# A change to a kernel

A Trainium2 kernel in raw Bass. Each change is traced through the code before it is run; then its result is given, and at the end why.

## The inputs

From the reference program:

~~~python
kernel_name = 'mk_xattn_seq_d4_seqx_r8_5ddb6a'
~~~

The reference program's inputs, by name, type and shape:

~~~text
x: float32 [16, 128, 256]
ctx_2048: float32 [16, 128, 256]
mask_BxS2_ik0: int32 [16, 128]
mask_1x1xSxS2_fc1: float32 [1, 1, 128, 128]
mask_Bx1xSxS2_ff1: float32 [16, 1, 128, 128]
L0_xattn_Wq: float32 [128, 128]
L0_xattn_Wk: float32 [128, 128]
L0_xattn_Wv: float32 [128, 128]
L0_xattn_Wo: float32 [128, 128]
L0_xattn_ln_q_g: float32 [128]
L0_xattn_ln_q_b: float32 [128]
L0_xattn_ln_kv_g: float32 [128]
L0_xattn_ln_kv_b: float32 [128]
L0_xattn_ffn_ln_g: float32 [128]
L0_xattn_ffn_ln_b: float32 [128]
L0_xattn_W1: float32 [128, 256]
L0_xattn_b1: float32 [256]
L0_xattn_W2: float32 [256, 128]
L0_xattn_b2: float32 [128]
L1_xattn_q_w: float32 [256, 256]
L1_xattn_q_b: float32 [256]
L1_xattn_kv_w: float32 [256, 512]
L1_xattn_kv_b: float32 [512]
L1_xattn_out_w: float32 [256, 256]
L1_xattn_out_b: float32 [256]
L1_xattn_postnorm_w: float32 [256]
L1_xattn_mlp_w1: float32 [256, 1024]
L1_xattn_mlp_b1: float32 [1024]
L1_xattn_mlp_w2: float32 [1024, 256]
L1_xattn_mlp_b2: float32 [256]
L2_xattn_ln1_scale: float32 [256]
L2_xattn_ln1_offset: float32 [256]
L2_xattn_wq1: float32 [256, 2048]
L2_xattn_bq1: float32 [2048]
L2_xattn_wk1: float32 [256, 2048]
L2_xattn_bk1: float32 [2048]
L2_xattn_wv1: float32 [256, 2048]
L2_xattn_bv1: float32 [2048]
L2_xattn_wo1: float32 [2048, 256]
L2_xattn_bo1: float32 [256]
L2_xattn_bias_k1: float32 [1, 1, 16, 128]
L2_xattn_bias_v1: float32 [1, 1, 16, 128]
L2_xattn_ln2_scale: float32 [256]
L2_xattn_ln2_offset: float32 [256]
L2_xattn_wq2: float32 [256, 2048]
L2_xattn_bq2: float32 [2048]
L2_xattn_wk2: float32 [256, 2048]
L2_xattn_bk2: float32 [2048]
L2_xattn_wv2: float32 [256, 2048]
L2_xattn_bv2: float32 [2048]
L2_xattn_wo2: float32 [2048, 256]
L2_xattn_bo2: float32 [256]
L2_xattn_bias_k2: float32 [1, 1, 16, 128]
L2_xattn_bias_v2: float32 [1, 1, 16, 128]
L2_xattn_ln_mlp_scale: float32 [256]
L2_xattn_ln_mlp_offset: float32 [256]
L2_xattn_w_fc1: float32 [256, 1024]
L2_xattn_b_fc1: float32 [1024]
L2_xattn_w_fc2: float32 [1024, 256]
L2_xattn_b_fc2: float32 [256]
L3_xattn_ln1_s: float32 [256]
L3_xattn_ln1_b: float32 [256]
L3_xattn_w_qkv: float32 [256, 768]
L3_xattn_b_qkv: float32 [768]
L3_xattn_w_ao: float32 [256, 256]
L3_xattn_b_ao: float32 [256]
L3_xattn_ln2_s: float32 [256]
L3_xattn_ln2_b: float32 [256]
L3_xattn_w_q: float32 [256, 256]
L3_xattn_b_q: float32 [256]
L3_xattn_w_kv: float32 [256, 512]
L3_xattn_b_kv: float32 [512]
L3_xattn_w_co: float32 [256, 256]
L3_xattn_b_co: float32 [256]
L3_xattn_ln3_s: float32 [256]
L3_xattn_ln3_b: float32 [256]
L3_xattn_w1: float32 [256, 1024]
L3_xattn_b1: float32 [1024]
L3_xattn_w2: float32 [1024, 256]
L3_xattn_b2: float32 [256]
~~~

## The kernel

This version passes the check below. Parts that the changes do not touch are left out, as marked.

~~~python
from contextlib import ExitStack
import numpy as np
import concourse.bass as bass
from concourse import mybir
F32 = mybir.dt.float32
F32R = mybir.dt.float32r
BF16 = mybir.dt.bfloat16
I32 = mybir.dt.int32
ALU = mybir.AluOpType
ACT = mybir.ActivationFunctionType
AX = mybir.AxisListType.X
P = 128
B = 16
D = 256
S = 128
# ... lines 16 to 49 left out
def make_constants(pool, c):
    pool.memset(c.ident[:, :], 0.0).then_inc(c.made, 1)
# ... lines 52 to 59 left out
    for m in (c.ident, c.ident_bf):
# ... lines 61 to 67 left out
def inverse_root(pool, c, chain, at, value, out, eps, n):
    small = c.epsilons[:, 0 if eps == 1e-5 else 1:1 if eps == 1e-5 else 2].unsqueeze(1).to_broadcast([P, n, 1])
    pool.tensor_tensor(out=out, in0=value, in1=small, op=ALU.add).then_inc(chain, 1)
    pool.wait_ge(chain, at + 1)
    return pool.tensor_tensor(out=out, in0=out, in1=c.minus_half[:, 0:n].unsqueeze(2), op=ALU.pow)
def product(pe, out, left, right, start, stop):
    for n, (a, b) in enumerate(((0, 0), (1, 0), (0, 1))):
        last = pe.matmul(out, left[a], right[b], start=(start and n == 0), stop=(stop and n == 2))
    return last
class Ahead1:
    def __init__(self, c, sb):
        self.c = c
        self.ctx_in = sb("ctx_in", [P, 2, B, S])
        self.mask_int = sb("mask_int", [P, B], I32)
        self.mask_col = sb("mask_col", [P, B])
        self.mask_row_int = sb("mask_row_int", [P, B, S], I32)
        self.mask_row = sb("mask_row", [P, B, S], BF16)
# ... lines 85 to 88 left out
    def fetch(self, sync, masks_loaded, ctx_loaded):
        c = self.c
        sync.dma_start(self.mask_int[:, :], c.dram["mask_T"]).then_inc(masks_loaded, 16)
        sync.dma_start(self.mask_row_int[:, :, :],
                       c.dram["mask"].rearrange("(a b) s -> a b s", a=1).to_broadcast([P, B, S])).then_inc(masks_loaded, 16)
        for g in range(4):
            for t in range(2):
                src = c.dram["ctx_T"][4 * g:4 * g + 4, t * P:(t + 1) * P, :].rearrange("b p s -> p b s")
                sync.dma_start(self.ctx_in[:, t, 4 * g:4 * g + 4, :], src).then_inc(ctx_loaded, 16)
        sync.wait_ge(ctx_loaded, 16 * 8)
    def make(self, pool, made):
# ... lines 100 to 105 left out
        pool.memset(self.V[:, :, :, :, 16:17], 1.0)
        for t in range(2):
            pool.tensor_tensor(out=self.q_bias[:, t, :], in0=self.q_scale[:, :],
                               in1=c.col("l1_q_b", t).to_broadcast([P, 2]), op=ALU.mult)
    def masks(self, dve, masks_loaded, n):
        if n == 0:
            dve.wait_ge(masks_loaded, 32)
            dve.tensor_scalar(out=self.mask_col[:, :], in0=self.mask_int[:, :], scalar1=0.0, scalar2=NEG,
                              op0=ALU.is_equal, op1=ALU.mult)
        dve.tensor_scalar(out=self.mask_row[:, 4 * n:4 * n + 4, :], in0=self.mask_row_int[:, 4 * n:4 * n + 4, :],
                          scalar1=0.0, scalar2=NEG, op0=ALU.is_equal, op1=ALU.mult)
class Ending0:
# ... lines 118 to 132 stand in the diff
    def untangle(self, pe):
        for qt, bank in enumerate((self.first, self.second)):
            for j in range(4):
                at = j % 2 * 2 * S + qt * P
                last = pe.transpose(bank[:, j * P:(j + 1) * P], self.c.slots0[:, j // 2, at:at + P], self.c.ident[:, :])
            last.then_inc(self.untangled, 1)
    def context_T(self, pe):
        pe.wait_ge(self.shared, 2)
# ... lines 141 to 171 stand in the diff
            dve.wait_ge(self.untangled, qt + 1)
            slot = bank[:, :].rearrange("p (j m n) -> p m j n", j=4, m=4)
            by_head = self.rden[:, qt, :, :].rearrange("p (m j) n -> p m j n", m=4)
            dve.reciprocal(by_head, slot[:, :, :, 8:9]).then_inc(self.rden_done, 1)
            dve.wait_ge(self.rden_done, qt + 1)
            dve.tensor_tensor(out=self.ctx_q[:, qt, :].rearrange("p (m j d) -> p m j d", m=4, j=4),
                              in0=slot[:, :, :, 0:8], in1=by_head.to_broadcast([P, 4, 4, 8]), op=ALU.mult)\
# ... lines 179 to 205 stand in the diff
    groups = 8
    with ExitStack() as ctx:
        def sb(n, shape, dt=F32):
            return ctx.enter_context(nc.sbuf_tensor(f"l0_mlp_{n}", shape, dt))
        sems, held = [], ExitStack()
        def sem(n):
            sems.append(held.enter_context(nc.semaphore(f"l0_mlp_{n}")))
            return sems[-1]
        w1, w2 = c.w["l0_w1"], c.w["l0_w2"]
        hT = sb("hT", [P, 2, 2, BANK])
        w1_parts = [sb(f"w1_{n}", [P, 2 * P], F32R) for n in ("high", "low")]
        n_parts = [sb(f"n_{n}", [P, 2, BANK], F32R) for n in ("high", "low")]
        psum = [ctx.enter_context(nc.psum_tensor(f"l0_mlp_psum{i}", [P, BANK], F32)) for i in range(8)]
# ... lines 219 to 224 left out
        ending = Ending0(c, sb, sem, psum[6:8])
        ctx.callback(hand_over, c, held, sems)
        block = ctx.enter_context(nc.Block())
        def tokens(g):
            return slice(g * BANK, (g + 1) * BANK)
# ... lines 230 to 233 left out
        def _(pe):
# ... lines 235 to 243 left out
            def down(g):
                if g >= 2:
                    pe.wait_ge(down_free, g - 1)
                for f in range(2):
                    pe.wait_ge(up_free, 2 * g + f + 1)
                    last = pe.matmul(down_banks[g % 2][:, :], w2[:, f, :], hT[:, g % 2, f, :],
                                     start=(f == 0), stop=(f == 1))
                last.then_inc(down_full, 1)
            up(0)
            ending.untangle(pe)
            for g in range(groups):
                if g + 1 < groups:
                    up(g + 1)
# ... lines 257 to 262 stand in the diff
                    ending.back(pe)
                if g == 4:
                    ending.renormed(pe)
        @block.scalar
        def _(act):
            act.activation(w1_parts[0][:, :], w1[:, 0, :], ACT.Copy).then_inc(w1_rounded, 1)
            for g in range(groups):
                for f in range(2):
                    act.wait_ge(up_full, 2 * g + f + 1)
                    if g >= 2 and f == 0:
                        act.wait_ge(down_full, g - 1)
                    act.activation(hT[:, g % 2, f, :], up_banks[(2 * g + f) % 4][:, :], ACT.Gelu,
# ... lines 275 to 280 stand in the diff
                    ending.norm(act)
        @block.gpsimd
        def _(pool):
            pool.wait_ge(w1_rounded, 1)
            pool.tensor_tensor(out=w1_parts[1][:, :], in0=w1[:, 0, :], in1=w1_parts[0][:, :].bitcast(F32),
                               op=ALU.subtract).then_inc(w1_ready, 1)
            c.ahead1.make(pool, ahead_made)
            ending.root(pool)
            clear_stale(pool, c)
        @block.vector
        def _(dve):
            def split(g):
                if g >= 2:
                    dve.wait_ge(up_full, 2 * (g - 2) + 2)
                if g == groups - 1:
                    dve.wait_ge(ending.normed, 1)
                high, low = (part[:, g % 2, :] for part in n_parts)
                dve.tensor_copy(high, c.nT_flat[:, tokens(g)]).then_inc(n_rounded, 1)
                dve.wait_ge(n_rounded, g + 1)
                dve.tensor_tensor(out=low, in0=c.nT_flat[:, tokens(g)], in1=high.bitcast(F32), op=ALU.subtract)\
# ... lines 301 to 308 left out
            ending.share(dve)
            for g in range(groups):
                if g + 2 < groups:
                    split(g + 2)
                if g == 4:
                    ending.scale(dve)
                add(g)
                if g == 1:
                    ending.add(dve)
                if g == 3:
                    ending.statistics(dve)
                if 1 <= g < 5:
                    c.ahead1.masks(dve, masks_loaded, g - 1)
class Order:
# ... lines 323 to 326 left out
    def run(self, stages):
        for stage, *at in self.steps:
            if stage in stages:
                stages[stage](*at)
# ... lines 331 to 337 left out
def order2():
# ... lines 339 to 342 left out
    steps = [("stats", 0), ("value_weights", 0), ("scaled", 0), ("heads", 0), ("value", 0, 0), ("stats", 1),
             ("normed", 0, 0), ("value", 0, 1), ("normed", 0, 1), ("key", 0), ("heads", 1), ("value", 0, 2), ("query", 0),
             ("biased", 0), ("heads", 2), ("heads", 3)]
    for p in range(STEPS2 + 6):
        def step(stage, behind):
            if 0 <= p - behind < STEPS2:
                steps.append((stage, p - behind))
# ... lines 350 to 370 left out
        steps.extend(("stats", n) for n, at in norm_at.items() if at == p)
    return Order(steps)
def attention2(c):
# ... lines 374 to 377 left out
    with ExitStack() as ctx:
        def sb(n, shape, dt=F32):
            return ctx.enter_context(nc.sbuf_tensor(f"l2_{n}", shape, dt))
        sems, held = [], ExitStack()
        def sem(n):
            sems.append(held.enter_context(nc.semaphore(f"l2_{n}")))
            return sems[-1]
# ... lines 385 to 392 left out
        stats = sb("stats", [P, 4, 6])
        mean_var = sb("mean_var", [P, 4, 2])
        rstd = sb("rstd", [P, 4, 1])
# ... lines 396 to 406 left out
        def bank(n, shape):
            return ctx.enter_context(nc.psum_tensor(f"l2_{n}_psum", shape, F32))
# ... lines 409 to 423 left out
        rstd_part, rstd_done = sem("rstd_part"), sem("rstd_done")
# ... lines 425 to 443 left out
        def batches(g):
            return slice(4 * g, 4 * g + 4)
# ... lines 446 to 457 left out
        def _(sync):
# ... lines 459 to 465 left out
            def load_rows(n):
                a, hg = n // 4 + 1, n % 4
                sync.dma_start(value_rows[:, n % 2, :, :],
                               c.dram[f"l2_rows{a}"][:, hg * BANK:(hg + 1) * BANK]
                               .rearrange("(a v) n -> a v n", a=1).to_broadcast([P, 2, BANK]))\
# ... lines 471 to 492 left out
        def _(pool):
# ... lines 494 to 497 left out
            def heads(j):
# ... lines 499 to 509 left out
                pool.tensor_tensor(out=high, in0=raw, in1=c.one[:, :].to_broadcast([P, 3 * D]), op=ALU.mult)\
# ... lines 511 to 513 left out
            def value_weights(n):
                i = n % 2
                high, low = value_tiles(n)
                if n:
# ... lines 518 to 520 left out
                    pool.tensor_tensor(out=high, in0=value_raw[:, :], in1=c.one[:, :].to_broadcast([P, 2 * BANK]),
# ... lines 522 to 531 left out
            def stats_root(n):
                pool.wait_ge(var_done, n + 1)
                inverse_root(pool, c, rstd_part, n, mean_var[:, :, 1:2], rstd[:, :, :], 1e-5, 4).then_inc(rstd_done, 1)
# ... lines 535 to 540 left out
            def biased(n):
                a, g = n // 4, n % 4
                x = c.x[:, batches(g), :]
                bias = c.row(f"l2_bo{a + 1}").unsqueeze(1).to_broadcast([P, 4, D])
                pool.wait_ge(xn_done, n + 1)
                pool.tensor_tensor(out=x, in0=x, in1=bias, op=ALU.add).then_inc(x_biased, 1)
            order.run({"biased": biased, "heads": heads, "value_weights": value_weights, "stats": stats_root, "normed": normed})
            clear_stale(pool, c)
        @block.tensor
        def _(pe):
# ... lines 551 to 590 left out
            def turn(s):
# ... lines 592 to 595 left out
                for i in range(4):
                    last = pe.transpose(t_bank[:, i * S:(i + 1) * S], probs[:, i, 0:S], c.ident[:, :])
# ... lines 598 to 621 left out
            def normed(n, t):
# ... lines 623 to 626 left out
                for i in range(4):
                    last = pe.transpose(t_bank[:, i * S:(i + 1) * S], xn[:, i, t * P:(t + 1) * P], c.ident[:, :])
# ... lines 629 to 633 left out
        def _(act):
            act.wait_ge(set_up, 2)
            def query(s):
# ... lines 637 to 639 left out
                act.activation(QT[:, :], q_bank[:, :], ACT.Identity,
                               bias=query_bias[:, layer(s), head(s):head(s) + 1], scale=scale).then_inc(q_free, 1)
            def key(s):
                act.activation(KT[:, :, S:W], vector("bias_k", s).unsqueeze(1).to_broadcast([P, 4, 1]), ACT.Copy)
                act.wait_ge(k_full, s + 1)
                act.activation(KT[:, :, 0:S], k_bank[:, :].rearrange("p (i k) -> p i k", i=4), ACT.Identity,
                               bias=vector("bk", s), scale=1.0).then_inc(k_free, 1)
            def context_high(s):
# ... lines 648 to 650 left out
                act.activation(context[0][:, :], c_bank[:, :], ACT.Identity, bias=vector("bias_v", s), scale=1.0)\
# ... lines 652 to 660 left out
            def normed(n, t):
# ... lines 662 to 666 left out
                act.activation(n_in[0][:, t, batches(g), :], full, ACT.Identity, bias=beta, scale=gamma)
                if n:
                    act.wait_ge(n_ready, 2 * (n - 1) + t + 1)
                act.activation(n_full[:, t, :], t_bank[:, :], ACT.Identity, bias=beta, scale=gamma).then_inc(t_free, 1)
            def heads(j):
                if j < FIRST_HEADS:
                    raw, high, _ = head_tiles(j)
                    act.wait_ge(heads_loaded[j % 2], 16 * (j // 2 + 1))
                    act.activation(high, raw, ACT.Copy).then_inc(first_head_high, 1)
            def value_weights(n):
                if n == 0:
                    high, _ = value_tiles(0)
                    act.wait_ge(values_loaded, 16)
                    act.activation(high, value_raw[:, :], ACT.Copy).then_inc(first_value_high, 1)
# ... lines 681 to 683 left out
        def _(dve):
            def stats_of(n):
# ... lines 686 to 688 left out
                for i in range(4):
                    last = dve.bn_stats(stats[:, i, :], c.x[:, 4 * g + i, :])
                last.then_inc(stats_done, 1)
                dve.wait_ge(stats_done, n + 1)
                for i in range(4):
                    last = dve.bn_aggr(mean_var[:, i, :], stats[:, i, :])
                last.then_inc(var_done, 1)
            def scaled(n):
# ... lines 697 to 700 left out
                for i in range(4):
                    last = dve.scalar_tensor_tensor(out=xn[:, i, :], in0=c.x[:, 4 * g + i, :],
                                                    scalar=mean_var[:, i, 0:1], in1=rstd[:, i, :].to_broadcast([P, D]),
# ... lines 704 to 734 left out
            def share(s):
# ... lines 736 to 738 left out
                dve.tensor_tensor(out=probs[:, :, 0:S], in0=probs[:, :, 0:S],
                                  in1=rden[:, :].unsqueeze(2).to_broadcast([P, 4, S]), op=ALU.mult)\
# ... lines 741 to 753 left out
            order.run({"heads": heads, "value_weights": value_weights,
                       "stats": stats_of, "scaled": scaled, "turn": turn, "score": maxima,
# ... lines 756 to 764 left out
AT0 = {
    "place": (-5.54,),
    "stats": (-3.23,),
# ... lines 768 to 788 left out
    "untangle": (0.49, 0.79),
    "share": (0.96, 1.3),
    "context_T": (1.14,),
    "turned_T": (1.4,),
    "out": (1.19,),
    "added": (1.65,),
    "back": (1.38,),
    "back_a": (1.9,),
    "stats_b": (2.48,),
    "root_b": (1.6,),
    "scaled_b": (2.79,),
    "renormed": (2.6,),
    "renormed_a": (3.09,),
# ... lines 802 to 812 stand in the diff
    return Order([step[1:] for step in sorted(steps, key=lambda step: step[0])])
def attention0(c):
    nc = c.nc
    order = order0()
    KEYS = 2 * P
    with ExitStack() as ctx:
        def sb(n, shape, dt=F32):
            return ctx.enter_context(nc.sbuf_tensor(f"l0_{n}", shape, dt))
        sems, held = [], ExitStack()
        def sem(n):
            sems.append(held.enter_context(nc.semaphore(f"l0_{n}")))
            return sems[-1]
        x_in = sb("x_in", [P, 4, 4, P])
        stats = sb("stats", [P, 4, 6])
        mean_var = sb("mean_var", [P, 2, 4, 2])
        rstd = sb("rstd", [P, 2, 4, 1])
        shift = sb("shift", [P, 2, 4, 1])
        xn = sb("xn", [P, 2, 4, P])
        tokens = c.tokens0
# ... lines 832 to 844 left out
        ctx_T = sb("ctx_T", [P, KEYS])
# ... lines 846 to 849 left out
        rn = sb("rn", [P, 2, P])
        banks = [ctx.enter_context(nc.psum_tensor(f"l0_psum{i}", [P, BANK], F32)) for i in range(8)]
        score_banks = banks[0:4]
        work = Ring(banks[4:8], [sem(f"work{i}_full") for i in range(4)], [sem(f"work{i}_free") for i in range(4)],
                    order.place("normed", "project", "value", "rows", "neg_T", "context", "untangle", "context_T", "out",
                                "back", "renormed"))
# ... lines 856 to 859 left out
        rstd_part, rstd_done, xn_done = sem("rstd_part"), sem("rstd_done"), sem("xn_done")
# ... lines 861 to 878 left out
        def _(sync):
            def load(u):
                if u >= 4:
                    sync.wait_ge(xn_done, u - 3)
                for half, name in enumerate(("x_T", "ctx_T")):
# ... lines 884 to 894 left out
            sync.dma_start(c.rows[:, :], c.dram["rows"].rearrange("(a n) -> a n", a=1).to_broadcast([P, N_ROWS]))\
                .then_inc(c.rest_loaded, 16)
            load_weights(sync, c, LAYER1_WEIGHTS, c.l1_loaded)
            for u in range(4, B):
# ... lines 899 to 901 left out
        def _(pool):
# ... lines 903 to 908 left out
            def root(u):
# ... lines 910 to 912 left out
                inverse_root(pool, c, rstd_part, u, mean_var[:, u % 2, :, 1:2], rstd[:, u % 2, :, :], 1e-5, 4)\
                    .then_inc(rstd_done, 1)
                pool.tensor_scalar(out=shift[:, u % 2, :, :], in0=mean_var[:, u % 2, :, 0:1], scalar1=-1.0, scalar2=None,
# ... lines 916 to 918 left out
                pool.tensor_tensor(out=shift[:, u % 2, :, :], in0=shift[:, u % 2, :, :], in1=rstd[:, u % 2, :, :],
                                   op=ALU.mult).then_inc(shift_done, 1)
            def make_blocks(u):
# ... lines 922 to 925 left out
                q = Q[:, u % 2, :].unsqueeze(1).to_broadcast(shape)
                own = c.halves(8).unsqueeze(2).to_broadcast(shape)
                pool.tensor_tensor(out=blocks[:, u % 2, :, :], in0=q, in1=own, op=ALU.mult).then_inc(blocks_done, 1)
            def round_blocks(u):
# ... lines 930 to 933 left out
                q = Q[:, u % 2, :].unsqueeze(1).to_broadcast(shape)
                own = c.halves(8).unsqueeze(2).to_broadcast(shape)
# ... lines 936 to 948 left out
            def root_b(u):
# ... lines 950 to 952 left out
                inverse_root(pool, c, rstd_b_part, u, mean_var_b[:, u % 2, :, 1:2], rstd_b[:, u % 2, :, :], 1e-5, 2)\
# ... lines 954 to 958 left out
        def _(pe):
# ... lines 960 to 967 left out
            def normed(u):
                pe.wait_ge(xn_done, u + 1)
                bank, full = claim("normed", u)
                for i in range(4):
                    last = pe.transpose(bank[:, i * P:(i + 1) * P], xn[:, u % 2, i, :], c.ident[:, :])
# ... lines 973 to 986 left out
            def rows(u, i):
                qt, w, g = i // 8, i // 4 % 2, i % 4
                at = slice(32 * g, 32 * g + 32)
# ... lines 990 to 1004 left out
            def score(u, z):
# ... lines 1006 to 1011 left out
                for e in range(2):
                    for g in range(4):
                        at = slice(32 * g, 32 * g + 32)
# ... lines 1015 to 1017 left out
                    for g in range(4):
                        at = slice(32 * g, 32 * g + 32)
                        last = pe.matmul(score_banks[g][:, e * KEYS:(e + 1) * KEYS],
                                         c.select8[at, 2 * w + e:2 * w + e + 1].to_broadcast([32, P]),
# ... lines 1022 to 1036 left out
            def untangle(u, qt):
# ... lines 1038 to 1040 left out
                for j in range(4):
                    at = j % 2 * KEYS + qt * P
                    last = pe.transpose(bank[:, j * P:(j + 1) * P], slots[:, j // 2, at:at + P], c.ident[:, :])
                last.then_inc(full, 1)
            def context_T(u):
# ... lines 1046 to 1048 left out
                for qt in range(2):
                    last = pe.transpose(bank[:, qt * P:(qt + 1) * P], ctx_q[:, qt, :], c.ident[:, :])
                last.then_inc(full, 1)
            def out(u):
                emptied(pe, "context_T", u)
                bank, full = claim("out", u)
                pe.matmul(bank[:, 0:KEYS], c.w["l0_wo"][:, 0, :], ctx_T[:, :], start=True, stop=True).then_inc(full, 1)
            def back(u):
                emptied(pe, "out", u)
                bank, full = claim("back", u)
                for qt in range(2):
                    at = u * KEYS + qt * P
                    last = pe.transpose(bank[:, qt * P:(qt + 1) * P], c.acc_flat[:, at:at + P], c.ident[:, :])
                last.then_inc(full, 1)
            def renormed(u):
                pe.wait_ge(rn_done, u + 1)
                bank, full = claim("renormed", u)
                for qt in range(2):
                    last = pe.transpose(bank[:, qt * P:(qt + 1) * P], rn[:, qt, :], c.ident[:, :])
                last.then_inc(full, 1)
            order.run({"normed": normed, "project": project, "value": value, "rows": rows, "neg_T": neg_turned,
                       "score": score, "context": context, "untangle": untangle, "context_T": context_T, "out": out,
                       "back": back, "renormed": renormed})
        @block.scalar
        def _(act):
            act.wait_ge(c.cols_loaded, 16)
            def scaled(u):
# ... lines 1076 to 1078 left out
                for i in range(4):
                    last = act.activation(xn[:, u % 2, i, :], x_in[:, u % 4, i, :], ACT.Identity,
                                          bias=shift[:, u % 2, i, :], scale=rstd[:, u % 2, i, :])
                last.then_inc(xn_done, 1)
            def normed(u):
# ... lines 1084 to 1088 left out
                for half, name in enumerate(("q", "kv")):
                    at = slice(half * KEYS, (half + 1) * KEYS)
                    last = act.activation(tokens[:, u % 4, at], bank[:, at], ACT.Identity,
                                          bias=c.col(f"l0_{name}_b", 0), scale=c.col(f"l0_{name}_g", 0))
                last.then_inc(free, 1)
            def project(u):
# ... lines 1095 to 1101 left out
                act.activation(Q[:, u % 2, :], bank[:, 0:KEYS], ACT.Copy, scale=8.0 ** -0.5)
                act.activation(K[:, u % 2, :], bank[:, KEYS:], ACT.Copy)
                act.activation(K_round[:, u % 2, :], bank[:, KEYS:], ACT.Copy).then_inc(free, 1)
            def neg_turned(u):
# ... lines 1106 to 1109 left out
                act.activation(neg_T[:, u % 2, :], bank[:, :].bitcast(BF16)[:, 0:KEYS], ACT.Copy).then_inc(free, 1)
# ... lines 1111 to 1118 left out
            def slots_of(u, w):
# ... lines 1120 to 1124 left out
                act.activation(slots[:, w, :], bank[:, :], ACT.Copy).then_inc(free, 1)
            def turned_T(u):
# ... lines 1127 to 1130 left out
                act.activation(ctx_T[:, :], bank[:, 0:KEYS], ACT.Copy).then_inc(free, 1)
            def back(u):
                bank, full, free, k = work("back", u)
# ... lines 1134 to 1136 left out
                act.activation(r[:, u % 2, :, :], bank[:, 0:KEYS].rearrange("p (t n) -> p t n", t=2), ACT.Copy)\
                    .then_inc(free, 1)
            def renormed(u):
                bank, full, free, k = work("renormed", u)
                act.wait_ge(full, k + 1)
                act.activation(c.nT_flat[:, u * KEYS:(u + 1) * KEYS], bank[:, 0:KEYS], ACT.Identity,
                               bias=c.col("l0_ffn_b", 0), scale=c.col("l0_ffn_g", 0)).then_inc(free, 1)
            order.run({"scaled": scaled, "normed_a": normed, "project_a": project, "neg_T_a": neg_turned, "exponents": exponents, "slots": slots_of,
                       "turned_T": turned_T, "back_a": back, "renormed_a": renormed})
        @block.vector
        def _(dve):
# ... lines 1148 to 1152 left out
            def stats_of(u):
# ... lines 1154 to 1158 left out
                for i in range(4):
                    last = dve.bn_stats(stats[:, i, :], x_in[:, u % 4, i, :])
                last.then_inc(stats_done, 1)
                dve.wait_ge(stats_done, u + 1)
                for i in range(4):
                    last = dve.bn_aggr(mean_var[:, u % 2, i, :], stats[:, i, :])
# ... lines 1165 to 1181 left out
            def share(u, qt):
# ... lines 1183 to 1190 left out
                dve.tensor_tensor(out=ctx_q[:, qt, :].rearrange("p (m j d) -> p m j d", m=4, j=4),
                                  in0=slot[:, :, :, 0:8], in1=by_head.to_broadcast([P, 4, 4, 8]), op=ALU.mult)\
                    .then_inc(free, 1)
            def added(u):
                bank, full, free, k = work("out", u)
                dve.wait_ge(full, k + 1)
                dve.tensor_tensor(out=c.acc_flat[:, u * KEYS:(u + 1) * KEYS], in0=tokens[:, u % 4, 0:KEYS],
                                  in1=bank[:, 0:KEYS], op=ALU.add).then_inc(free, 1)
            def stats_b_of(u):
                emptied(dve, "back", u)
# ... lines 1201 to 1204 left out
                for qt in range(2):
                    last = dve.bn_stats(stats_b[:, qt, :], r[:, u % 2, qt, :])
                last.then_inc(stats_b_done, 1)
                dve.wait_ge(stats_b_done, u + 1)
                for qt in range(2):
                    last = dve.bn_aggr(mean_var_b[:, u % 2, qt, :], stats_b[:, qt, :])
                last.then_inc(var_b_done, 1)
            def scaled_b(u):
# ... lines 1213 to 1215 left out
                for qt in range(2):
                    last = dve.scalar_tensor_tensor(out=rn[:, qt, :], in0=r[:, u % 2, qt, :],
                                                    scalar=mean_var_b[:, u % 2, qt, 0:1],
                                                    in1=rstd_b[:, u % 2, qt, :].to_broadcast([P, P]),
                                                    op0=ALU.subtract, op1=ALU.mult)
                last.then_inc(rn_done, 1)
            order.run({"stats": stats_of, "values": values, "maximum": maximum,
# ... lines 1223 to 1259 left out
def order1():
    steps = []
    for stage, at in AT1.items():
        for u in range(0, B, 2 if stage in GROUP_STAGES1 else 1):
            job = u // 2 if stage in GROUP_STAGES1 else u
            for part, t in enumerate(at):
                steps.append((u + t, stage, job, part) if len(at) > 1 else (u + t, stage, job))
    return Order([step[1:] for step in sorted(steps, key=lambda step: step[0])])
def attention1(c):
    nc = c.nc
    order = order1()
    KEYS = 2 * S
    with ExitStack() as ctx:
        def sb(n, shape, dt=F32):
            return ctx.enter_context(nc.sbuf_tensor(f"l1_{n}", shape, dt))
        sems, held = [], ExitStack()
        def sem(n):
            sems.append(held.enter_context(nc.semaphore(f"l1_{n}")))
            return sems[-1]
# ... lines 1279 to 1292 left out
        ctx_T = sb("ctx_T", [P, 2, S])
# ... lines 1294 to 1296 left out
        rstd = sb("rstd", [P, 4, 1])
        rn = sb("rn", [P, 2, D])
# ... lines 1299 to 1308 left out
        rstd_part, rstd_done, rn_done = sem("rstd_part"), sem("rstd_done"), sem("rn_done")
# ... lines 1310 to 1318 left out
        def _(pool):
# ... lines 1320 to 1335 left out
            def root(n):
                at = slice(2 * (n % 2), 2 * (n % 2) + 2)
# ... lines 1338 to 1340 left out
                inverse_root(pool, c, rstd_part, n, mean_square[:, at, :], rstd[:, at, :], 1e-6, 2).then_inc(rstd_done, 1)
# ... lines 1342 to 1344 left out
        def _(pe):
# ... lines 1346 to 1353 left out
            def turn_x(n):
                bank, full = claim("x_T", n)
                for t in range(2):
                    for i in range(2):
                        last = pe.transpose(of_pair(bank)[:, t, i, :], c.x[:, 2 * n + i, t * P:(t + 1) * P], c.ident[:, :])
# ... lines 1359 to 1385 left out
            def rows(u, i):
                t, g = i // 4, i % 4
                n, b = u // 2, u % 2
                at = slice(32 * g, 32 * g + 32)
# ... lines 1390 to 1404 left out
            def score(u, half):
# ... lines 1406 to 1413 left out
                for t in range(2):
                    for g in range(4):
                        at = slice(32 * g, 32 * g + 32)
# ... lines 1417 to 1419 left out
                    for e in range(2):
                        for g in range(4):
                            at = slice(32 * g, 32 * g + 32)
                            m = 2 * e + t
                            last = pe.matmul(score_banks[g][:, (2 * t + e) * S:(2 * t + e + 1) * S],
                                             c.select8[at, m:m + 1].to_broadcast([32, P]), neg_T[at, u % 2, :],
# ... lines 1426 to 1441 left out
            def untangle(u):
                emptied(pe, "context", u)
                bank, full = claim("untangle", u)
                for m in range(4):
                    last = pe.transpose(bank[:, m * P:(m + 1) * P], slots[:, m * S:(m + 1) * S], c.ident[:, :])
                last.then_inc(full, 1)
            def context_T(u):
                emptied(pe, "untangle", u)
                bank, full = claim("context_T", u)
                for t in range(2):
                    last = pe.transpose(bank[:, t * S:(t + 1) * S], ctx_q[:, t * P:(t + 1) * P], c.ident[:, :])
                last.then_inc(full, 1)
            def out(u):
                emptied(pe, "context_T", u)
                bank, full = claim("out", u)
                for t in range(2):
                    last = pe.matmul(bank[:, 0:D], ctx_T[:, t, :], c.w["l1_wo"][:, t, :], start=(t == 0), stop=(t == 1))
                last.then_inc(full, 1)
            def normed(n):
                pe.wait_ge(rn_done, n + 1)
                bank, full = claim("normed", n)
                for t in range(2):
                    for i in range(2):
                        last = pe.transpose(of_pair(bank)[:, t, i, :], rn[:, i, t * P:(t + 1) * P], c.ident[:, :])
# ... lines 1466 to 1470 left out
        def _(act):
            def turned_x(n):
# ... lines 1473 to 1477 left out
                act.activation(x_T[:, n % 2, :, :, :], bank[:, :].rearrange("p (t b s) -> p t b s", t=2, b=2), ACT.Copy)\
                    .then_inc(free, 1)
            def query(n):
# ... lines 1481 to 1485 left out
                for t in range(2):
                    for e in range(2):
                        last = act.activation(blocks[:, n % 2, t, e, :, :],
                                              bank[:, t * D:(t + 1) * D].rearrange("p (b s) -> p b s", b=2), ACT.Identity,
                                              bias=q_bias[:, t, e:e + 1], scale=q_scale[:, e:e + 1])
                last.then_inc(free, 1)
            def key(n, t):
# ... lines 1493 to 1497 left out
                act.activation(K[:, n % 2, t, :, :, :].rearrange("p b h s -> p h b s"),
                               bank[:, :].rearrange("p (h b s) -> p h b s", h=2, b=2), ACT.Identity,
                               bias=c.col("l1_k_b", t), scale=1.0).then_inc(free, 1)
            def neg_turned(u):
# ... lines 1502 to 1505 left out
                act.activation(neg_T[:, u % 2, :], bank[:, :].bitcast(BF16)[:, 0:S], ACT.Copy).then_inc(free, 1)
# ... lines 1507 to 1514 left out
            def slots_of(u):
# ... lines 1516 to 1519 left out
                act.activation(slots[:, :], bank[:, :], ACT.Copy).then_inc(free, 1)
            def turned_T(u):
# ... lines 1522 to 1525 left out
                act.activation(ctx_T[:, :, :], bank[:, 0:2 * S].rearrange("p (t s) -> p t s", t=2), ACT.Copy).then_inc(free, 1)
            def scaled(n):
# ... lines 1528 to 1530 left out
                for i in range(2):
                    u = 2 * n + i
                    last = act.activation(rn[:, i, :], r[:, u % 4, :], ACT.Copy, scale=rstd[:, u % 4, :])
                last.then_inc(rn_done, 1)
            def normed(n):
                bank, full, free, k = work("normed", n)
                act.wait_ge(full, k + 1)
                for t in range(2):
                    last = act.activation(c.nT[:, t, 2 * n:2 * n + 2, :],
                                          bank[:, t * D:(t + 1) * D].rearrange("p (b s) -> p b s", b=2), ACT.Copy,
# ... lines 1541 to 1545 left out
        def _(dve):
            def values(u):
# ... lines 1548 to 1551 left out
                bias = c.row("l1_v_b").rearrange("p (h d) -> p h d", h=H).unsqueeze(1).to_broadcast([P, 2, H, 16])
# ... lines 1553 to 1571 left out
            def share(u):
# ... lines 1573 to 1580 left out
                dve.tensor_tensor(out=ctx_q[:, :].rearrange("p (x e d) -> p e x d", x=8, e=2), in0=slot[:, :, :, 0:16],
                                  in1=by_head.to_broadcast([P, 2, 8, 16]), op=ALU.mult).then_inc(free, 1)
# ... lines 1583 to 1598 left out
class Feed:
    def __init__(self, c, sb, sem, name, func, finish, parts=None, late=None, early=None):
# ... lines 1601 to 1615 left out
        if late:
            self.stats, self.mean_var, self.rstd = sb("stats", [P, 4, 6]), sb("mean_var", [P, 4, 2]), sb("rstd", [P, 4, 1])
            self.xn = sb("xn", [P, 4, D])
            self.stats_done, self.var_done = sem("stats_done"), sem("var_done")
            self.rstd_part, self.rstd_done = sem("rstd_part"), sem("rstd_done")
# ... lines 1621 to 1643 left out
    def scalar(self, act):
        def w1_high(q):
# ... lines 1646 to 1648 left out
            act.activation(high, raw, ACT.Copy).then_inc(self.w1_rounded, 1)
        def w2_high(q):
# ... lines 1651 to 1653 left out
            act.activation(high, raw, ACT.Copy).then_inc(self.w2_rounded, 1)
# ... lines 1655 to 1665 left out
        def late_normed(t):
# ... lines 1667 to 1675 left out
            act.activation(self.n_full[:, t, :], bank[:, :], ACT.Identity, bias=beta, scale=gamma).then_inc(free, 1)
# ... lines 1677 to 1839 left out
def feed_forward(c, name, func, finish, load_ahead=None, parts=None, beside=None, late=None, early=None):
# ... lines 1841 to 1843 left out
    with ExitStack() as ctx:
        def sb(n, shape, dt=F32):
            return ctx.enter_context(nc.sbuf_tensor(f"{name}_mlp_{n}", shape, dt))
        sems, held = [], ExitStack()
        def sem(n):
            sems.append(held.enter_context(nc.semaphore(f"{name}_mlp_{n}")))
            return sems[-1]
# ... lines 1851 to 1859 left out
        def _(sync):
# ... lines 1861 to 1868 left out
            if store:
                sync.wait_ge(stored, 16 * B)
# ... lines 1871 to 1920 left out
        at = AT3[stage]
# ... lines 1922 to 1924 left out
        for stage in ("product", "mask", "maximum", "exponents", "turn", "turned", "score", "value", "values", "context",
                      "slots", "untangle", "share", "context_T", "turned_T", "out", "added"):
# ... lines 1927 to 1938 left out
def attention3(c):
    nc = c.nc
    order = order3()
    with ExitStack() as ctx:
        def sb(n, shape, dt=F32):
            return ctx.enter_context(nc.sbuf_tensor(f"l3_{n}", shape, dt))
        sems, held = [], ExitStack()
        def sem(n):
            sems.append(held.enter_context(nc.semaphore(f"l3_{n}")))
            return sems[-1]
# ... lines 1949 to 1952 left out
        stats = sb("stats", [P, 4, 6])
        mean_var = sb("mean_var", [P, 4, 2])
        rstd = sb("rstd", [P, 4, 1])
# ... lines 1956 to 1966 left out
        ctx_T = sb("ctx_T", [P, 2, S])
# ... lines 1968 to 1976 left out
        rstd_part, rstd_done = sem("rstd_part"), sem("rstd_done")
# ... lines 1978 to 2010 left out
        def _(pool):
# ... lines 2012 to 2025 left out
            def root(n):
# ... lines 2027 to 2029 left out
                inverse_root(pool, c, rstd_part, n - 1, mean_var[:, :, 1:2], rstd[:, :, :], 1e-5, 4).then_inc(rstd_done, 1)
# ... lines 2031 to 2152 left out
        def _(act):
# ... lines 2154 to 2189 left out
            def turned(u, r):
                if r >= 2:
# ... lines 2192 to 2195 left out
                    act.activation(PT[:, u % 2, r, :], bank[:, :], ACT.Copy).then_inc(free, 1)
            def slots_of(u):
# ... lines 2198 to 2201 left out
                act.activation(slots[:, :], bank[:, :], ACT.Copy).then_inc(free, 1)
            def turned_T(u):
# ... lines 2204 to 2207 left out
                act.activation(ctx_T[:, :, :], bank[:, 0:2 * S].rearrange("p (t s) -> p t s", t=2), ACT.Copy).then_inc(free, 1)
# ... lines 2209 to 2211 left out
        def _(dve):
# ... lines 2213 to 2215 left out
            def stats_of(n, i):
# ... lines 2217 to 2220 left out
                dve.bn_stats(stats[:, i, :], c.x[:, n % 4 * 4 + i, :]).then_inc(stats_done, 1)
                dve.wait_ge(stats_done, 4 * n + i - 3)
                dve.bn_aggr(mean_var[:, i, :], stats[:, i, :]).then_inc(var_done, 1)
# ... lines 2224 to 2260 left out
            def share(u):
# ... lines 2262 to 2269 left out
                dve.tensor_tensor(out=ctx_q[:, :].rearrange("p (t x d) -> p x t d", t=2, x=8), in0=slot[:, :, :, 0:16],
                                  in1=by_head.to_broadcast([P, 8, 2, 16]), op=ALU.mult).then_inc(free, 1)
# ... lines 2272 to 2279 left out
def build(nc, dram, out):
# ... lines 2281 to 2283 left out
    with ExitStack() as ctx:
        def sb(n, shape, dt=F32):
            return ctx.enter_context(nc.sbuf_tensor(n, shape, dt))
# ... lines 2287 to 2290 left out
        c.ident = sb("ident", [P, P])
# ... lines 2292 to 2331 left out
                tile = dram["ctx_T"][:, t * P:(t + 1) * P, :].rearrange("b p s -> p b s")
# ... lines 2333 to 2341 left out
        def tokens_T(scope, name, side="left"):
            return scope.enter_context(nc.sbuf_tensor(name, [P, 2 * B * S], F32, side=side))
        def by_batch(flat):
            return flat[:, :].rearrange("p (t b s) -> p t b s", t=2, b=B)
        with ExitStack() as mid:
            with ExitStack() as two:
                with ExitStack() as early:
# ... lines 2349 to 2353 left out
                    with ExitStack() as one:
                        with ExitStack() as zero:
                            c.slots0 = zero.enter_context(nc.sbuf_tensor("l0_slots", [P, 2, BANK], F32, side="right"))
                            c.tokens0 = zero.enter_context(nc.sbuf_tensor("l0_tokens", [P, 4, 4 * S], F32, side="right"))
                            with nc.sbuf_tensor("pos", [P, 4, P], F32) as pos:
                                c.pos = pos
                                attention0(c)
                            c.ahead1 = Ahead1(c, lambda n, shape, dt=F32:
                                              one.enter_context(nc.sbuf_tensor(f"l1_{n}", shape, dt)))
# ... lines 2363 to 2382 left out
        for last in c.stale:
# ... lines 2384 to 2487 left out
~~~

## The check

Each version is built for the chip and then run in the instruction-level simulator with its race detector on. The run must end, and the outputs must be finite and agree with the reference within bounds. A version can fail by a data race, a semaphore race, a deadlock, NaN or inf, wrong values, a read of memory that it has not written, or a refusal by the build. The simulator fills memory that was never written with NaN and refuses most reads of bytes that still belong to an earlier tile.

## Change 1, to the kernel above

~~~diff
--- before.py
+++ after.py
@@ -118,15 +118,17 @@
     def __init__(self, c, sb, sem, banks):
         self.c = c
         self.first, self.second = banks
-        self.at = slice((B - 1) * 2 * S, B * 2 * S)
+        self.last = slice((B - 1) * 2 * S, B * 2 * S)
+        self.before_last = slice((B - 2) * 2 * S, (B - 1) * 2 * S)
+        self.both = slice((B - 2) * 2 * S, B * 2 * S)
         self.rden, self.ctx_q = sb("rden", [P, 2, H, 1]), sb("ctx_q", [P, 2, P])
-        self.ctx_T, self.r = sb("ctx_T", [P, 2 * S]), sb("r", [P, 2, P])
-        self.stats, self.mean_var = sb("stats", [P, 2, 6]), sb("mean_var", [P, 2, 2])
-        self.rstd, self.rn = sb("rstd", [P, 2, 1]), sb("rn", [P, 2, P])
+        self.ctx_T, self.r = sb("ctx_T", [P, 2 * S]), sb("r", [P, 4, P])
+        self.stats, self.mean_var = sb("stats", [P, 4, 6]), sb("mean_var", [P, 4, 2])
+        self.rstd, self.rn = sb("rstd", [P, 4, 1]), sb("rn", [P, 4, P])
         self.untangled, self.rden_done, self.shared = sem("untangled"), sem("rden_done"), sem("shared")
         self.context_turned, self.ctx_T_done = sem("context_turned"), sem("ctx_T_done")
         self.out_made, self.out_added = sem("out_made"), sem("out_added")
-        self.back_made, self.r_done = sem("back_made"), sem("r_done")
+        self.before_turned, self.back_made, self.r_done = sem("before_turned"), sem("back_made"), sem("r_done")
         self.stats_done, self.var_done = sem("stats_done"), sem("var_done")
         self.rstd_part, self.rstd_done = sem("rstd_part"), sem("rstd_done")
         self.rn_done, self.rn_turned, self.normed = sem("rn_done"), sem("rn_turned"), sem("normed")
@@ -141,31 +143,42 @@
         for qt in range(2):
             last = pe.transpose(self.first[:, qt * P:(qt + 1) * P], self.ctx_q[:, qt, :], self.c.ident[:, :])
         last.then_inc(self.context_turned, 1)
+    def back_before(self, pe):
+        for t in range(2):
+            at = self.before_last.start + t * P
+            last = pe.transpose(self.first[:, (2 + t) * P:(3 + t) * P], self.c.acc_flat[:, at:at + P], self.c.ident[:, :])
+        last.then_inc(self.before_turned, 1)
     def make_out(self, pe):
         pe.wait_ge(self.ctx_T_done, 1)
         pe.matmul(self.second[:, 0:2 * S], self.c.w["l0_wo"][:, 0, :], self.ctx_T[:, :], start=True, stop=True)\
             .then_inc(self.out_made, 1)
     def back(self, pe):
         pe.wait_ge(self.out_added, 1)
+        pe.wait_ge(self.r_done, 1)
         for qt in range(2):
-            at = self.at.start + qt * P
+            at = self.last.start + qt * P
             last = pe.transpose(self.first[:, qt * P:(qt + 1) * P], self.c.acc_flat[:, at:at + P], self.c.ident[:, :])
         last.then_inc(self.back_made, 1)
     def renormed(self, pe):
         pe.wait_ge(self.rn_done, 1)
-        for qt in range(2):
-            last = pe.transpose(self.second[:, qt * P:(qt + 1) * P], self.rn[:, qt, :], self.c.ident[:, :])
+        for t in range(4):
+            last = pe.transpose(self.second[:, t * P:(t + 1) * P], self.rn[:, t, :], self.c.ident[:, :])
         last.then_inc(self.rn_turned, 1)
     def copy_ctx_T(self, act):
         act.wait_ge(self.context_turned, 1)
+        act.wait_ge(self.before_turned, 1)
         act.activation(self.ctx_T[:, :], self.first[:, 0:2 * S], ACT.Copy).then_inc(self.ctx_T_done, 1)
+    def copy_back_before(self, act):
+        act.wait_ge(self.before_turned, 1)
+        act.activation(self.r[:, 0:2, :], self.first[:, 2 * S:4 * S].rearrange("p (t n) -> p t n", t=2), ACT.Copy)\
+            .then_inc(self.r_done, 1)
     def copy_back(self, act):
         act.wait_ge(self.back_made, 1)
-        act.activation(self.r[:, :, :], self.first[:, 0:2 * S].rearrange("p (t n) -> p t n", t=2), ACT.Copy)\
+        act.activation(self.r[:, 2:4, :], self.first[:, 0:2 * S].rearrange("p (t n) -> p t n", t=2), ACT.Copy)\
             .then_inc(self.r_done, 1)
     def norm(self, act):
         act.wait_ge(self.rn_turned, 1)
-        act.activation(self.c.nT_flat[:, self.at], self.second[:, 0:2 * S], ACT.Identity,
+        act.activation(self.c.nT_flat[:, self.both], self.second[:, :], ACT.Identity,
                        bias=self.c.col("l0_ffn_b", 0), scale=self.c.col("l0_ffn_g", 0)).then_inc(self.normed, 1)
     def share(self, dve):
         for qt, bank in enumerate((self.first, self.second)):
@@ -179,27 +192,27 @@
                 .then_inc(self.shared, 1)
     def add(self, dve):
         dve.wait_ge(self.out_made, 1)
-        dve.tensor_tensor(out=self.c.acc_flat[:, self.at], in0=self.c.tokens0[:, (B - 1) % 4, 0:2 * S],
+        dve.tensor_tensor(out=self.c.acc_flat[:, self.last], in0=self.c.tokens0[:, (B - 1) % 4, 0:2 * S],
                           in1=self.second[:, 0:2 * S], op=ALU.add).then_inc(self.out_added, 1)
     def statistics(self, dve):
-        dve.wait_ge(self.r_done, 1)
-        for qt in range(2):
-            last = dve.bn_stats(self.stats[:, qt, :], self.r[:, qt, :])
+        dve.wait_ge(self.r_done, 2)
+        for t in range(4):
+            last = dve.bn_stats(self.stats[:, t, :], self.r[:, t, :])
         last.then_inc(self.stats_done, 1)
         dve.wait_ge(self.stats_done, 1)
-        for qt in range(2):
-            last = dve.bn_aggr(self.mean_var[:, qt, :], self.stats[:, qt, :])
+        for t in range(4):
+            last = dve.bn_aggr(self.mean_var[:, t, :], self.stats[:, t, :])
         last.then_inc(self.var_done, 1)
     def scale(self, dve):
         dve.wait_ge(self.rstd_done, 1)
-        for qt in range(2):
-            last = dve.scalar_tensor_tensor(out=self.rn[:, qt, :], in0=self.r[:, qt, :], scalar=self.mean_var[:, qt, 0:1],
-                                            in1=self.rstd[:, qt, :].to_broadcast([P, P]),
+        for t in range(4):
+            last = dve.scalar_tensor_tensor(out=self.rn[:, t, :], in0=self.r[:, t, :], scalar=self.mean_var[:, t, 0:1],
+                                            in1=self.rstd[:, t, :].to_broadcast([P, P]),
                                             op0=ALU.subtract, op1=ALU.mult)
         last.then_inc(self.rn_done, 1)
     def root(self, pool):
         pool.wait_ge(self.var_done, 1)
-        inverse_root(pool, self.c, self.rstd_part, 0, self.mean_var[:, :, 1:2], self.rstd[:, :, :], 1e-5, 2)\
+        inverse_root(pool, self.c, self.rstd_part, 0, self.mean_var[:, :, 1:2], self.rstd[:, :, :], 1e-5, 4)\
             .then_inc(self.rstd_done, 1)
 def feed_forward0(c):
     nc = c.nc
@@ -257,6 +270,7 @@
                 down(g)
                 if g == 0:
                     ending.context_T(pe)
+                    ending.back_before(pe)
                 if g == 1:
                     ending.make_out(pe)
                 if g == 2:
@@ -275,6 +289,7 @@
                                    bias=c.col("l0_b1", f), scale=1.0).then_inc(up_free, 1)
                 if g == 1:
                     ending.copy_ctx_T(act)
+                    ending.copy_back_before(act)
                 if g == 3:
                     ending.copy_back(act)
                 if g == 5:
@@ -802,11 +817,12 @@
 }
 ENDING0 = ("untangle", "share", "context_T", "turned_T", "out", "added", "back", "back_a", "stats_b", "root_b", "scaled_b",
            "renormed", "renormed_a")
+ENDING0_BEFORE = ENDING0[ENDING0.index("back"):]
 def order0():
     steps = []
     for u in range(B):
         for stage, at in AT0.items():
-            if u == B - 1 and stage in ENDING0:
+            if u == B - 1 and stage in ENDING0 or u == B - 2 and stage in ENDING0_BEFORE:
                 continue
             for part, t in enumerate(at):
                 steps.append((u + t, stage, u, part) if len(at) > 1 else (u + t, stage, u))
~~~

### Trace

1. The hunks, in order.
- `__init__`: `self.at` becomes `self.last`; `before_last` and `both` are added. `r` and `rn` go to [P,4,P], `stats`, `mean_var` and `rstd` to four rows. One new semaphore, `before_turned`.
- `back_before` (PE, new): batch 14 of `acc_flat` into `first[:, 256:512]`. `back` gains a wait on `r_done`. `renormed` does four transposes into all of `second`.
- `copy_ctx_T` gains a wait on `before_turned`. `copy_back_before` (ACT, new) fills `r[:, 0:2, :]`; `copy_back` fills `r[:, 2:4, :]`. `norm` writes `nT_flat[:, both]`.
- `add`, `statistics`, `scale`, `root`: renamed slice, four rows, `r_done` wait of 2, n=4.
- `feed_forward0`: `back_before` on PE at g=0, `copy_back_before` on ACT at g=1.
- `order0`: batch 14 drops its stages from `back` onward.

2. Indices. With B=16 and S=128, `last` is 3840:4096, `before_last` 3584:3840 and `both` 3584:4096. `tokens(7)` is `slice(7 * 512, 8 * 512)`, which is 3584:4096. `tokens(6)` ends at 3584, after batch 13. Does any split read batch 14 early? Only `split(7)` does, and it has `if g == groups - 1: dve.wait_ge(ending.normed, 1)`. That wait now covers exactly the columns `norm` writes. Closed.

3. What `order0` drops. `ENDING0[ENDING0.index("back"):]` is back, back_a, stats_b, root_b, scaled_b, renormed, renormed_a. For u=14, `out` and `added` stay, so DVE still writes `acc_flat[:, 3584:3840]` in `added(14)`. `and` binds tighter than `or`, so the condition reads as intended. All engines run the same order, so producer and consumer vanish together.
Apart from the ring's, the counted waits in these stages use at most `u + 1`: the last is u=13, for instance `rn_done` at 14, with 14 increments. None of the kept printed stages waits for a dropped one.

4. Can the ring stall once places are removed? `order.place(...)` builds places from the steps, so places after `back(14)` and `renormed(14)` shift. The ring has four banks. If a claim waits for the use four places earlier, removing an entry makes that use the same one or an earlier one in PE order, which only relaxes the wait. `Ring` itself is left out; both ends use the same place table through `work`, `claim` and `emptied`. No fault on the printed lines.

5. Who orders `added(14)` before `back_before`? The new read of `self.c.acc_flat` carries no wait of its own. It follows the `pe.wait_ge(self.shared, 2)` of `context_T` on PE. `attention0` runs as its own block before `feed_forward0`, and `untangle` likewise reads `slots0`, written by ACT in `attention0`. More directly: `untangle(pe)` → DVE `share` → `shared` 2 → `context_T`. `share` is issued on DVE, the engine that ran `added(14)`. The DVE queue is strict FIFO by the Trainium skill's PSUM page, and an increment attached to an engine instruction fires on its completion. A `shared` of 2 therefore comes after `added(14)`. Closed by `pe.wait_ge(self.shared, 2)`.

6. Bank `first`. `untangle` fills all 512 columns. DVE reads them in `share`, and `shared` reaches 2 before `context_T` writes 0:256 and `back_before` writes 256:512. Both writers are PE transposes of fp32. The Trainium skill (PSUM) says a first matmul clears written bits of the whole bank, not data, so 0:256 survives; nothing accumulates here.
Could ACT read 0:256 while PE writes 256:512 of the same bank? The skill says that collides even at disjoint columns. `copy_ctx_T` has `act.wait_ge(self.before_turned, 1)`, and that increment sits on the last transpose of `back_before`. Closed.

7. The reverse collision: `back` writes `first[:, 0:256]` while `copy_back_before` may still read 256:512. `out_added` follows only `copy_ctx_T`, not the second copy. The added `pe.wait_ge(self.r_done, 1)` covers it: `r_done` is 1 only on completion of `copy_back_before`.
Can the second increment satisfy that wait? `copy_back` waits for `back_made`, which PE gives after this wait. So the value 1 has one source and no semaphore race follows. `copy_back` then raises it to 2.

8. Bank `second`. `make_out` writes 0:256 at g=1; DVE `add` reads it and raises `out_added`. `renormed` writes 0:512 after `rn_done` 1, which DVE raises in `scale` at g=4, after its g=1 `add`. `norm` reads all 512 columns after `rn_turned`, on the fourth transpose. No later printed writer of `second` exists. Four transposes of 128 fp32 fill 2048 bytes, exactly one bank.

9. Deadlock, by hand.
- g=0: PE runs up(1), down(0), `context_T`, `back_before`; DVE reached `share` before its loop.
- g=1: ACT finishes both Gelus, then its two copies; their waits come from PE at g=0. PE runs up(2), down(1), then `make_out` waits for `ctx_T_done`. DVE `add` waits for `out_made`.
- g=2: PE up(3), down(2), `back`; needs `out_added` from DVE g=1 and `r_done` from ACT g=1, neither waiting on `back`.
- g=3: ACT `copy_back`; DVE `statistics` waits for `r_done` 2, available.
- Pool: `root` waits for `var_done`, raises `rstd_done`.
- g=4: DVE runs split(6), then `scale`, then add(4); PE `renormed` follows down(4), which add(4) needs.
- g=5: ACT `norm`; DVE split(7) waits for `normed`. PE up(6) needs split(6), already done. No cycle.

10. Same-engine hazards and shapes. `bn_stats` t=0..3 carry an increment on the last; `dve.wait_ge(stats_done, 1)` stands before `bn_aggr`. Is row 0 complete when row 3 is? The strict FIFO closes that. `r` rows 0:2 and 2:4 are written by ACT in order, so `r_done` 2 covers both. `scale` reads `mean_var` after var_done → Pool → `rstd_done`.
`inverse_root` with n=4 takes [P,4,1] values, and `c.minus_half[:, 0:4]` fits because `stats_root` also asks for four. All four rows of `rn` exist before `rn_done`. GpSimd touches only SBUF.

11. The tail. `add(7)` writes batch 14 of `acc_flat` after down(7), which is issued on PE long after `back_before`, and matmuls complete in program order. Row order holds too: `rn` rows 0:2 are batch 14, landing in `second[:, 0:256]` and then `nT_flat[:, 3584:3840]`; rows 2:4 land in 3840:4096. Values match.
No printed line uses the old `self.at`. SBUF growth is 2048 bytes for `r` and `rn` plus 72 bytes of small tiles per partition; the total cannot be formed. One semaphore more, made through `sem`, so it enters `sems` and is handed over.

12. Weighing. No fault was found. The riskiest access is ACT and PE sharing bank `first`; `act.wait_ge(self.before_turned, 1)` and `pe.wait_ge(self.r_done, 1)` close it on both sides. The residue is unseen space and the unseen `Ring`. The forecast is a pass.

Verdict before the run: it passes the check (chance of passing: 88 in 100).

### Result

The version passed the check.

## Why change 1 passed

A near version failed with a data race:

~~~text
PsumBankConflict: PSUM bank conflict (core 0): Activation READ(l0_mlp_psum6) and the earlier PE WRITE(l0_mlp_psum6) both use PSUM bank 6, partitions 0-31, and nothing orders them: the earlier instruction is PE instruction #2455 and engine Activation is only synchronized with PE instructions through #2453.
Prior Instruction I-5944 :  PE Matmult out=[dt.float32@l0_mlp_psum6_set+384:[[512, 128], [1, 128]]] in=[dt.float32@ident_set:[[128, 128], [1, 128]], dt.float32@x_set+3712:[[4096, 128], [1, 128]]] start_tensor_calc=True stop_tensor_calc=True is_transpose=True tile_size=(128, 128) tile_position=(0, 0)  update:S[l0_mlp_before_turned]++1
[cut]
~~~

From that version to this one:

~~~diff
--- before.py
+++ after.py
@@ -155,4 +155,5 @@
     def back(self, pe):
         pe.wait_ge(self.out_added, 1)
+        pe.wait_ge(self.r_done, 1)
         for qt in range(2):
             at = self.last.start + qt * P
@@ -166,4 +167,5 @@
     def copy_ctx_T(self, act):
         act.wait_ge(self.context_turned, 1)
+        act.wait_ge(self.before_turned, 1)
         act.activation(self.ctx_T[:, :], self.first[:, 0:2 * S], ACT.Copy).then_inc(self.ctx_T_done, 1)
     def copy_back_before(self, act):
@@ -288,5 +290,4 @@
                 if g == 1:
                     ending.copy_ctx_T(act)
-                if g == 2:
                     ending.copy_back_before(act)
                 if g == 3:
~~~

The version holds where PE and ACT share PSUM bank `first`. At g=0 PE issues `context_T`, which raises `context_turned`, and then `back_before`, whose four-byte columns 256:512 lie in the same bank. ACT then reads columns 0:256 in `copy_ctx_T`. `context_turned` covers only the earlier transposes; `act.wait_ge(self.before_turned, 1)` makes the read follow the last transpose of `back_before`.

The near version lacks that line. Its message names `l0_mlp_psum6`, which is `first` (`psum[6:8]`), and a PE transpose that carries `update:S[l0_mlp_before_turned]++1`. Activation was synchronized only through PE instruction #2453, while that transpose is #2455, so it is likely that the reader is `copy_ctx_T`. The part of the message shown does not name the ACT instruction, but every other printed ACT read of `first` comes after a wait for `before_turned`. Two transposes per `back_before` fit the gap: #2453 would be the last of `context_T`.

The other differing lines guard the reverse direction. With `copy_back_before` at g=2, `out_added` orders `back` after `copy_ctx_T` but not after that copy; `pe.wait_ge(self.r_done, 1)` does so here. Whether that pair would also have been reported is not run.

The rule is the PSUM skill page's: two engines on one bank and quadrant collide even at disjoint columns. The message applies it.

On a chip. No chip run of this version is shown, and a pass in the simulator leaves that open.

The trace in hindsight. The forecast was right. Step 6 decided it, with step 7 for the opposite direction: both name the shared bank and the wait that orders it. The recounted slices (3584:3840, 3840:4096, 3584:4096), the 2048 bytes of one bank and the 2048 bytes of growth for `r` and `rn` stand. Step 4 rested on the left-out `Ring`, and step 11 left the SBUF total open; the pass settles both for this build. Step 3 spoke only for the printed stages.

To carry over. When a change puts a second PE result into other columns of a PSUM bank that another engine reads, check that each reader waits for the last PE write to the bank, and that each later PE write waits for the last reader, whatever the columns.
